# A change to a kernel

A Trainium2 kernel in raw Bass for eight cores. Each change is traced through the code before it is run; then its result is given, and at the end why.

## The inputs

From the reference program:

~~~python
kernel_name = 'mk_flamingo_gated_d2_seqx_r8_ea9c28'
~~~

The reference program's inputs, by name, type and shape, before any split over the cores:

~~~text
x: float32 [4, 256, 256]
ctx_1024: float32 [4, 256, 128]
g_xattn: float32 [2]
g_ffn: float32 [2]
L0_xattn_in_proj_w: float32 [256, 128]
L0_xattn_conv_w: float32 [256, 4]
L0_xattn_conv_b: float32 [256]
L0_xattn_x_proj_w: float32 [40, 256]
L0_xattn_dt_proj_w: float32 [256, 8]
L0_xattn_dt_proj_b: float32 [256]
L0_xattn_A_log: float32 [256, 16]
L0_xattn_D: float32 [256]
L0_ffn_gate_w: float32 [14, 256]
L0_ffn_cls_w: float32 [14, 256]
L0_ffn_extra_scale: float32 [14]
L0_ffn_extra_bias: float32 [14]
L0_ffn_wg: float32 [14, 176, 256]
L0_ffn_wu: float32 [14, 176, 256]
L0_ffn_wd: float32 [14, 256, 176]
L0_ffn_sg: float32 [352, 256]
L0_ffn_su: float32 [352, 256]
L0_ffn_sd: float32 [256, 352]
L1_xattn_in_proj_w: float32 [256, 128]
L1_xattn_conv_w: float32 [256, 1, 4]
L1_xattn_conv_b: float32 [256]
L1_xattn_x_proj_w: float32 [40, 256]
L1_xattn_dt_proj_w: float32 [256, 8]
L1_xattn_dt_proj_b: float32 [256]
L1_xattn_A_log: float32 [256, 16]
L1_xattn_D: float32 [256]
L1_ffn_router_w: float32 [16, 256]
L1_ffn_router_bias: float32 [16]
L1_ffn_Wu: float32 [16, 256, 128]
L1_ffn_Wg: float32 [16, 256, 128]
L1_ffn_Wd: float32 [16, 128, 256]
L1_ffn_Su: float32 [1, 256, 256]
L1_ffn_Sg: float32 [1, 256, 256]
L1_ffn_Sd: float32 [1, 256, 256]
~~~

## The kernel

This version passes the check below. Parts that the changes do not touch are left out, as marked.

~~~python
from contextlib import ExitStack
import concourse.bass as bass
from concourse import mybir
import numpy as np
F32 = mybir.dt.float32
BF16 = mybir.dt.bfloat16
F32R = mybir.dt.float32r
U32 = mybir.dt.uint32
ALU = mybir.AluOpType
ACT = mybir.ActivationFunctionType
AX_X = mybir.AxisListType.X
P = 128
CORES = 8
NB = 4
L = 256
D = 256
DCTX = 128
NH = D // P
OWN = L // NH
NS = 16
DR = 8
TAPS = 4
PAD = TAPS - 1
NQ = NS // 2
UNITS = 2 * NQ
GRP = 32
EXPERTS = (14, 16)
INTER = (176, 128)
SHARED = (352, 256)
PIECE = 256
HIDDEN = tuple(EXPERTS[y] * INTER[y] + SHARED[y] for y in range(2))
NP = tuple(HIDDEN[y] // PIECE for y in range(2))
# ... lines 33 to 38 left out
RW = (2 * EXPERTS[0], EXPERTS[1])
TOKENS = (NH, 1)
FFN = [(0, j, t) for j in range(NP[0] - 2) for t in range(NH)]
FFN += [(0, j, t) for t in range(NH) for j in range(NP[0] - 2, NP[0])]
FFN += [(1, j, 0) for j in range(NP[1])]
FIRST = (0, NP[0] * NH)
BY_TILE = (0, NP[0] - 2, NP[0] - 1)
CHUNKS = D // P
# ... lines 47 to 55 left out
ROW, ROWCOLS = columns((("gates", 4), ("keep", NH), ("scale0", EXPERTS[0]), ("bias0", EXPERTS[0]),
                        ("bias1", EXPERTS[1])))
LAST_UNIT = NQ - 1
# ... lines 59 to 65 left out
HID_PLACES = 4
EARLY_PLACES = 6
DOWN_SPLITS = [(1, j) for j in range(NP[1])]
SPLIT_AT = (3, 6, 9, 12, 15, 18)
LAST_SPLIT, LATE_SPLIT_AT = 6, {1: 7, 2: 8}
EARLY_DOWNS, DOWN_SLOTS = 2, (19, 19)
UNWEIGHED = (0, 1)
# ... lines 73 to 82 stand in the diff
def parts_of(i):
    y, j, t = FFN[i]
    if j in BY_TILE:
        return [(blk, slice(t * P, (t + 1) * P), slice(blk * P, (blk + 1) * P)) for blk in range(CHUNKS)]
    return [(t, slice(0, L), slice(0, L))]
def segments(y, j):
    out, f = [], j * PIECE
    while f < (j + 1) * PIECE:
        if f < SHARED[y]:
            e, end = EXPERTS[y], SHARED[y]
        else:
            e = (f - SHARED[y]) // INTER[y]
            end = SHARED[y] + (e + 1) * INTER[y]
        end = min(end, (j + 1) * PIECE)
        out.append((f - j * PIECE, end - j * PIECE, e))
        f = end
    return out
def order():
    o = []
    o.extend([("brep", 0), ("brep", 1), ("crep", 0), ("decay", 0), ("prep", 1), ("bmul", 0)])
    for g in range(NQ):
# ... lines 104 to 116 left out
        if g + 1 < NQ:
            o.append(("crep", g + 1))
        if g >= 2:
            o.append(("sum", g - 2))
# ... lines 121 to 131 stand in the diff
    for j, k in enumerate(SPLIT_AT):
        slots.setdefault(k, []).extend([("hi", (1, j)), ("lo", (1, j))])
    for j in range(EARLY_DOWNS):
        slots.setdefault(DOWN_SLOTS[j], []).extend([("down_hi", (1, j)), ("down_lo", (1, j))])
    def ffn(y):
        n = NP[y] * TOKENS[y]
        def turn(steps):
            for m in steps:
                if 0 <= m < n:
                    o.extend([("turn_hid", FIRST[y] + m), ("hid_out", FIRST[y] + m)])
        def low(steps):
# ... lines 143 to 151 stand in the diff
            turned = (k - TURN_LAG,) if y else ()
# ... lines 153 to 160 stand in the diff
            elif y == 0:
                o.append(("x_first", 0))
            if k == 0:
                o.append(("logits", y))
            if k < n:
                o.append(("tanh", i))
            turn(turned)
# ... lines 168 to 174 stand in the diff
                o.append(("exp", y))
            if k == 0:
                o.append(("logits_out", y))
            for m in hidden:
# ... lines 179 to 184 left out
                if m < n:
                    o.append(("hidden", FIRST[y] + m))
                    if y == 0 and m in BY_VECTOR:
                        o.append(("weigh", m))
# ... lines 189 to 195 stand in the diff
                o.append(("exp", y))
            o.extend([("down", FIRST[y] + m) for m in down if 0 <= m < n])
            if y == 0:
                o.extend(slots.get(k, []))
# ... lines 200 to 207 left out
    o.extend([("own", 1), ("z_own", 1), ("gate", 1), ("turn_y", 1), ("renorm", 1), ("turn_x", 1), ("x_parts", 1)])
    ffn(1)
    o.append(("add_ffn", 1))
    return o
# ... lines 212 to 218 stand in the diff
        def ps(name, cols=512, on=stack):
            return on.enter_context(nc.psum_tensor(name, [P, cols], F32))
        def sem(name):
            return stack.enter_context(nc.semaphore(name))
# ... lines 223 to 228 left out
        row = sb("row", [P, ROWCOLS])
# ... lines 230 to 244 left out
        down_hi = sb("down_hi", [P, DOWN_PLACES, 2 * D], F32R)
        du = sb("du", [P, 2, NH, L])
# ... lines 247 to 252 stand in the diff
        mv = sb("mv", [P, NORMS, 2])
        rstd = sb("rstd", [P, NORMS])
# ... lines 255 to 257 left out
        z_normed = sb("z_normed", [P, NH, D])
        z_silu = sb("z_silu", [P, NH, L])
        gated = sb("gated", [P, NH, L])
        z_pick = sb("z_pick", [P, NH, OWN])
        z_acc = sb("z_acc", [P, NH, OWN])
        xn_next = sb("xn_next", [P, NH, L])
# ... lines 264 to 271 stand in the diff
        r_e = sb("r_e", [P, NH, NS])
        r_one = sb("r_one", [P, NH])
# ... lines 274 to 279 left out
        hid = sb("hid", [P, HID_PLACES, PIECE])
        hid_hi = sb("hid_hi", [P, 2, 2, P], F32R)
        hid_lo = sb("hid_lo", [P, 2, 2, P], F32R)
        with ExitStack() as early:
# ... lines 284 to 290 left out
            rest = sb("rest", [P, 2, L], on=early)
# ... lines 292 to 299 left out
        ps_t = ps("ps_t")
        ps_out = [ps(f"ps_out{t}") for t in range(NH)]
# ... lines 302 to 304 left out
        conv_s = [sem(f"conv_loaded{y}") for y in range(2)]
        ctx_s = [sem(f"ctx_loaded{y}") for y in range(2)]
# ... lines 307 to 313 stand in the diff
        stored = sem("stored")
        const_set = sem("const_set")
        shared_set = sem("shared_set")
# ... lines 317 to 331 left out
        proj_copied = sem("proj_copied")
# ... lines 333 to 346 left out
        skip_ready = sem("skip_ready")
        brep_psum = sem("brep_psum")
        crep_psum = sem("crep_psum")
        c_copied = sem("c_copied")
# ... lines 351 to 389 left out
        cw_ready = sem("cw_ready")
        wide_hi_done = sem("wide_hi_done")
        wide_lo_done = sem("wide_lo_done")
        gu_psum = sem("gu_psum")
        tanh_done = sem("tanh_done")
# ... lines 395 to 406 stand in the diff
        hid_t_ready = sem("hid_t_ready")
        hid_lo_ready = sem("hid_lo_ready")
# ... lines 409 to 425 left out
        def flat(a):
            return a.rearrange("p a b -> p (a b)")
# ... lines 428 to 435 left out
        def gu_bank(i):
            return ps_gu[i % GU_BANKS] if i < FIRST[1] else (*ps_gu, ps_b)[(i - FIRST[1]) % (GU_BANKS + 1)]
        def gu_before(i):
            return i - GU_BANKS if i < FIRST[1] + GU_BANKS else i - GU_BANKS - 1
# ... lines 440 to 446 stand in the diff
            return (ps_x, ps_t)[t]
# ... lines 448 to 456 stand in the diff
            return ps_x if FFN[i][:2] in DOWN_SPLITS and i % 2 else ps_t
        def hid_before(i):
            return next((m for m in reversed(range(FIRST[1], i)) if hid_bank(m) is hid_bank(i)), None)
        def pool_weighted(g):
            return g + 1 if g < LAST_UNIT - 1 else g + 2
        def wait_weighted(eng, g):
            eng.wait_ge(weighted_by_pool, pool_weighted(g))
            if g == LAST_UNIT:
                eng.wait_ge(weighted_by_vector, 1)
        def state_read(g):
            return (summed, g + 1) if g < NQ else (acc_done, g - NQ + 1)
        def halve_conv(eng, ops, y):
            eng.wait_ge(conv_s[y], 16)
            ops.tensor_scalar(flat(conv_half[:, y]), conv_col(y, "conv"), 0.5, None, ALU.mult).then_inc(conv_halved[y], 1)
        def softplus_rest(eng, ops, y):
            eng.wait_ge(sp_round, y + 1)
            ops.tensor_tensor(sp_q[:, y], sp_w[:, y], sp_q[:, y], ALU.subtract).then_inc(sp_rest, 1)
# ... lines 474 to 479 stand in the diff
            ops.tensor_tensor(bstack[3 * GRP:, y], rest[3 * GRP:, y], bstack[3 * GRP:, y],
                              ALU.subtract).then_inc(b_split, 1)
        def softplus_parts(y):
            return [slice(h * L, (h + 1) * L) for h in range(NH)] if y == 0 else [slice(0, NH * L)]
        def unit(g):
            return state[:, g % STATES].rearrange("p (h i l) -> p h i l", h=NH, i=2)
        def cmul(eng, ops, g, halves):
            c = c_now[:, g % 2].rearrange("p (i l) -> p i l", i=2).unsqueeze(1)
            eng.wait_ge(c_copied, g + 1)
            if g == LAST_UNIT:
                eng.wait_ge(scan_half, 1)
            else:
                eng.wait_ge(scan_done, g + 1)
# ... lines 493 to 497 left out
        def _(sp):
            def load(to, src, signal):
                sp.dma_start(to, src).then_inc(signal, 16)
# ... lines 501 to 511 left out
            load(pack[1][:], pack_in[1], pack_s[1])
            load(const[:], const_in, const_s)
            for j in range(EARLY_PLACES):
# ... lines 515 to 523 stand in the diff
            sp.wait_ge(a_exp, 2)
            sp.wait_ge(skip_ready, 2)
            for j in range(EARLY_PLACES, NP[0]):
# ... lines 527 to 535 stand in the diff
        @block.gpsimd
        def _(pool):
# ... lines 538 to 540 left out
            nc.gpsimd.memset(minus_half[:], -0.5)
            nc.gpsimd.memset(cw3[:], 0.0)
# ... lines 543 to 549 stand in the diff
                pool.wait_ge(wide_hi_done, j + 1)
# ... lines 551 to 560 stand in the diff
                if n == EARLY_DOWNS:
                    pool.wait_ge(cw_ready, 2)
                pool.wait_ge(down_hi_done, n + 1)
                nc.gpsimd.tensor_tensor(down_lo[:, j], down_w[:, j], down_hi[:, n % DOWN_PLACES].bitcast(F32),
                                        ALU.subtract).then_inc(down_lo_done, 1)
            def weigh_u(y):
                pool.wait_ge(pack_s[y], 16)
                pool.wait_ge(u_ready, NH * (y + 1))
                for h in range(NH):
                    ins = nc.gpsimd.tensor_scalar(skip[:, y, h], u[:, y, h], pk(y, "D")[:, h:h + 1], None, ALU.mult)
                ins.then_inc(skip_ready, 1)
# ... lines 572 to 580 left out
            weigh_u(0)
            for t in range(NH):
# ... lines 583 to 590 stand in the diff
                ins.then_inc(weighted_by_pool, 1)
                wait_weighted(pool, g)
                if g == NQ:
                    pool.sem_inc(acc_done, 1)
                else:
                    pool.wait_ge(acc_done, g - NQ)
                    nc.gpsimd.tensor_tensor(acc[:], acc[:], own, ALU.add).then_inc(acc_done, 1)
            for what, arg in steps:
# ... lines 599 to 612 left out
                    lo(arg[1])
                elif what == "down_lo":
# ... lines 615 to 626 stand in the diff
                elif what == "z_own":
                    for t in range(NH):
                        inverse_std(Z_NORM[1] + t)
        @block.scalar
        def _(act):
            def copy(to, src):
                return nc.scalar.activation(to, src, ACT.Identity)
            def hi(j):
                act.wait_ge(raw_s[1][j], 16)
                act.wait_ge(gu_psum, NH * (j + 1))
                copy(wide_hl[:, j, 1], wide_raw[:, j, 0]).then_inc(wide_hi_done, 1)
            def high_down(y, j):
# ... lines 639 to 642 left out
                else:
                    before = DOWN_SPLITS[n - DOWN_PLACES]
                    act.wait_ge(down_done, max(i for i, step in enumerate(FFN) if step[:2] == before) + 1)
                copy(down_hi[:, n % DOWN_PLACES], down_w[:, j]).then_inc(down_hi_done, 1)
# ... lines 647 to 691 left out
            def half_decays(g, h):
# ... lines 693 to 696 left out
                for i in range(2):
                    n = h * NS + 2 * (g - NQ) + i
                    ins = nc.scalar.activation(ps_x[:, i * L + 1:(i + 1) * L], delta[:, 1, h, 1:L], ACT.Exp,
                                               scale=a_neg[:, 1, n:n + 1])
                ins.then_inc(decay_ready, 1)
            def decays(g):
# ... lines 703 to 706 left out
                wait(act, scan_done, g - 1)
                for h in range(NH):
                    for i in range(2):
                        o, n = (h * 2 + i) * L, h * NS + 2 * g + i
                        ins = nc.scalar.activation(ps_decay[g % 2][:, o + 1:o + L], delta[:, 0, h, 1:L], ACT.Exp,
                                                   scale=a_neg[:, 0, n:n + 1])
# ... lines 713 to 723 stand in the diff
                    half_decays(*arg)
                elif what == "hi":
# ... lines 726 to 737 left out
                elif what == "dt":
                    dt_in(1)
                    copy(sp_w[:, 0], dt_bank(1)[:]).then_inc(dt_taken, 1)
                elif what == "dt_exp":
                    dt_exp_of(1)
                elif what == "z_norm":
                    act.wait_ge(z_shifted, NH)
                    for t in range(NH):
                        ins = nc.scalar.activation(z_normed[:, t], x[:, t], ACT.Identity, bias=z_shift[:, 0, t:t + 1],
# ... lines 747 to 763 left out
                elif what == "x_parts":
# ... lines 765 to 768 left out
                    for t in range(TOKENS[arg]):
                        act.wait_ge(xn_psum, NH * arg + t + 1)
                        copy(xn_next[:, :, t * P:(t + 1) * P], turned(t)).then_inc(xn_next_ready, 1)
                elif what == "scores":
                    if arg == 0:
                        ne = EXPERTS[0]
# ... lines 775 to 777 left out
                elif what == "exp":
                    nt, ne = TOKENS[arg], EXPERTS[arg]
                    act.wait_ge(router_exp_in, arg + 1)
                    nc.scalar.activation(r_e[:, 0:nt, 0:ne], r_a[:, 0:nt, 0:ne], ACT.Exp).then_inc(router_exp, 1)
                elif what == "tanh":
                    act.wait_ge(gu_psum, arg + 1)
                    wait(act, hid_done, arg + 1 - HIDS)
                    nc.scalar.activation(th[:, arg % HIDS], gu_bank(arg)[:, 0:PIECE], ACT.Tanh,
                                         scale=0.5).then_inc(tanh_done, 1)
                elif what == "hid_out":
                    act.wait_ge(hid_psum, turned_before(arg) + 1)
                    act.wait_ge(down_done, arg - 1)
# ... lines 790 to 803 stand in the diff
                pe.wait_ge(conv_s[y], 16)
                pe.wait_ge(ctx_s[y], 16)
# ... lines 806 to 808 left out
            def proj(y):
                pe.wait_ge(pack_s[y], 16)
                for h in range(NH):
                    pe.wait_ge(u_ready, NH * y + h + 1)
                    mm = pe.matmul(proj_bank(y)[:, 0:L], pk(y, "xp")[:, h * P:(h + 1) * P], u[:, y, h],
                                   start=(h == 0), stop=(h == 1))
                mm.then_inc(xdbl_psum, 1)
            def dt(y):
                pe.wait_ge(xdt_ready, y + 1)
                if y:
                    pe.wait_ge(proj_copied, 2)
                for h in range(NH):
                    mm = pe.matmul(dt_bank(y)[:, h * L:(h + 1) * L], pk(y, "w_dt")[0:DR + 1, h * P:(h + 1) * P],
                                   xdt[0:DR + 1, y], start=True, stop=True)
                mm.then_inc(dt_psum, 1)
# ... lines 824 to 834 left out
            def rep(bank, g, first, part, done):
                n = part.stop - part.start
                for i in range(2):
                    col = first + 2 * (g % NQ) + i
                    mm = pe.matmul(bank[:, i * n:(i + 1) * n], sel[:, col:col + 1].broadcast_to([P, P]),
                                   bstack[:, g // NQ, part], start=True, stop=True)
                mm.then_inc(done, 1)
            def add_up(g):
                if g == 0:
                    pe.wait_ge(const_s, 16)
                    pe.wait_ge(dt_taken, 1)
                    pe.wait_ge(skip_ready, 1)
                    pe.matmul(ps_out[0][:], ident, flat(skip[:, 0]), start=True, stop=False)
                if g == LAST_UNIT:
                    for n, h in enumerate(reversed(range(NH))):
                        pe.wait_ge(pair_added, n + 1)
                        mm = pe.matmul(ps_out[0][:, h * L:(h + 1) * L], ident, unit(g)[:, h, 0], start=False,
                                       stop=(h == 0))
                elif g == LAST_UNIT - 1:
                    for h in range(NH):
                        pe.wait_ge(weighted_by_pool, g + 1 + h)
                        for i in range(2):
                            mm = pe.matmul(ps_out[0][:, h * L:(h + 1) * L], ident, unit(g)[:, h, i], start=False,
                                           stop=False)
                else:
                    wait_weighted(pe, g)
# ... lines 861 to 873 stand in the diff
                mm.then_inc(done, 1)
            def turn_x(y, t):
                pe.wait_ge(normed_done, NH * y + t + 1)
                turn(turn_bank(t), [normed[:, t, d * P:(d + 1) * P] for d in range(NH)], xn_psum)
            for what, arg in steps:
                if what == "brep":
                    pe.wait_ge(b_split, arg // NQ + 1)
                    if arg == 0:
                        pe.wait_ge(sel_s, 16)
                    wait(pe, dbu_done, arg - 1 if arg < NQ else halves_done(arg, 0))
                    rep(b_bank(arg), arg, 0, slice(0, L), brep_psum)
                elif what == "crep":
                    if arg == 0:
# ... lines 887 to 896 stand in the diff
                    proj(1)
                elif what == "dt":
# ... lines 899 to 915 left out
                elif what == "logits":
                    pe.wait_ge(xn_next_ready, NH * arg + TOKENS[arg])
                    for t in range(TOKENS[arg]):
                        for d in range(NH):
                            mm = pe.matmul(logits_bank(arg)[:, t * 32:t * 32 + RW[arg]], xn_next[:, d, t * P:(t + 1) * P],
                                           router_w[arg][:, d], start=(d == 0), stop=(d == 1))
                    mm.then_inc(logits_psum, 1)
                elif what == "gate_up":
                    y, j, t = FFN[arg]
                    wait(pe, hid_done, gu_before(arg) + 1)
                    if y == 0:
# ... lines 927 to 929 left out
                        for blk, tokens, cols in parts_of(arg):
                            if tokens.stop == L:
                                pe.wait_ge(xn_next_ready, NH)
                            for side in range(2):
                                out_cols = slice(side * PIECE + cols.start, side * PIECE + cols.stop)
                                for d in range(NH):
                                    first = (d * 2 + side) * PIECE + blk * P
# ... lines 937 to 953 left out
                elif what == "turn_hid":
# ... lines 955 to 959 left out
                    for blk in range(2):
                        mm = pe.transpose(hid_bank(arg)[:, blk * P:(blk + 1) * P], hid[:, arg % HID_PLACES, blk * P:(blk + 1) * P],
                                          ident)
                    mm.then_inc(hid_psum, 1)
                elif what == "down":
                    y, j, t = FFN[arg]
                    pe.wait_ge(down_s[j], 16 * (y + 1))
                    if y == 0:
# ... lines 968 to 973 left out
                        for blk, tokens, cols in parts_of(arg):
                            for tile in range(tokens.start // P, tokens.stop // P):
                                at = cols.start + tile * P - tokens.start
                                mm = pe.matmul(ps_out[tile][:, 0:D], hid[:, arg % HID_PLACES, at:at + P],
# ... lines 978 to 988 left out
                    for k, (left, right) in enumerate(parts):
                        if k == 2:
                            pe.wait_ge(hid_lo_ready, splits_before(arg) + 1)
                        for blk in range(2):
                            mm = pe.matmul(ps_out[t][:, 0:D], left[:, arg % 2, blk], right[:, blk * D:(blk + 1) * D],
                                           start=(j == 0 and k == blk == 0),
                                           stop=(j == NP[y] - 1 and k == len(parts) - 1 and blk == 1))
                    mm.then_inc(down_done, 1)
                elif what == "cw_turn":
                    pe.wait_ge(cw_ready, 1)
                    pe.wait_ge(shared_set, NH)
# ... lines 1000 to 1016 stand in the diff
                dve.wait_ge(conv_halved[y], 1)
                for n, k in enumerate(reversed(range(PAD))):
                    for h in range(NH):
# ... lines 1020 to 1023 left out
                        nc.vector.scalar_tensor_tensor(out=xc[:, y, h], in0=in_bank(y, h)[:, k:k + L],
                                                       scalar=conv_half[:, y, h, k:k + 1], in1=xc[:, y, h],
                                                       op0=ALU.mult, op1=ALU.add).then_inc(tap_done[h], 1)
            def silu_conv(y):
                for h in range(NH):
                    dve.wait_ge(conv_tanh, NH * y + h + 1)
                    nc.vector.scalar_tensor_tensor(out=u[:, y, h], in0=v_th[:, y, h * L:(h + 1) * L], scalar=1.0,
                                                   in1=xc[:, y, h], op0=ALU.add, op1=ALU.mult).then_inc(u_ready, 1)
# ... lines 1032 to 1250 left out
            def rank(y):
                nt, ne = TOKENS[y], EXPERTS[y]
# ... lines 1253 to 1255 left out
                total, mk = r_sum[:, 0:nt], mask[:, 0:nt, 0:ne]
# ... lines 1257 to 1261 left out
                for t in range(nt):
                    ins = nc.vector.max(top[:, t], r_a[:, t, 0:ne])
                chain(ins)
                hold()
                for t in range(nt):
                    ins = nc.vector.max_index(top_i[:, t], top[:, t], r_a[:, t, 0:ne])
                chain(ins)
                chain(nc.vector.tensor_copy(top_f[:, 0:nt], top_i[:, 0:nt]))
                for place, to in ((0, mk), (1, a)):
                    ins = nc.vector.tensor_tensor(to, wide(iota[:, 0:ne]),
                                                  top_f[:, 0:nt, place:place + 1].broadcast_to([P, nt, ne]), ALU.is_equal)
                chain(ins)
                chain(nc.vector.tensor_tensor(mk, mk, a, ALU.add))
                if y == 0:
# ... lines 1276 to 1287 stand in the diff
                    chain(nc.vector.reciprocal(total, total))
                    nc.vector.scalar_tensor_tensor(out=cw[:, :, 0:ne], in0=e, scalar=0.5, in1=over(y, total), op0=ALU.mult,
                                                   op1=ALU.mult).then_inc(cw_ready, 1)
            def hidden(i):
# ... lines 1292 to 1294 left out
                if y == 0:
                    wait(dve, down_done, i + 1 - HID_PLACES)
# ... lines 1297 to 1302 left out
                if j:
                    dve.wait_ge(cw_ready, y + 1)
                wait(dve, hid_psum, turned_before(i) + 1 - HID_PLACES)
                for f0, f1, e in segments(y, j):
                    ins = nc.vector.scalar_tensor_tensor(out=to[:, f0:f1], in0=up[:, f0:f1], scalar=cw[:, 0, e:e + 1],
                                                         in1=th[:, i % HIDS, f0:f1], op0=ALU.mult, op1=ALU.mult)
# ... lines 1309 to 1315 stand in the diff
                if what == "bmul":
                    dve.wait_ge(du_ready, 1)
# ... lines 1318 to 1321 left out
                    nc.vector.tensor_tensor(unit(arg), du[:, 0].unsqueeze(2).broadcast_to([P, NH, 2, L]),
                                            b.unsqueeze(1).broadcast_to([P, NH, 2, L]), ALU.mult).then_inc(dbu_done, 1)
                elif what == "scan":
# ... lines 1325 to 1327 left out
                    if arg == LAST_UNIT:
                        half = NH * L
                        nc.vector.tensor_tensor_scan(s[:, 0:half], a[:, 0:half], s[:, 0:half], 0.0, ALU.mult,
                                                     ALU.add).then_inc(scan_half, 1)
                        nc.vector.tensor_tensor_scan(s[:, half:], a[:, half:], s[:, half:], 0.0, ALU.mult,
                                                     ALU.add).then_inc(scan_done, 1)
# ... lines 1334 to 1385 left out
                elif what == "silu":
                    dve.wait_ge(tanh_done, arg + 1)
                    nc.vector.scalar_tensor_tensor(out=th[:, arg % HIDS], in0=th[:, arg % HIDS], scalar=1.0,
                                                   in1=gu_bank(arg)[:, 0:PIECE], op0=ALU.add,
                                                   op1=ALU.mult).then_inc(silu_done, 1)
                elif what == "hidden":
# ... lines 1392 to 1401 stand in the diff
                                            flat(hid_hi[:, arg % 2]).bitcast(F32), ALU.subtract).then_inc(hid_lo_ready, 1)
                elif what == "add_ffn":
                    dve.wait_ge(down_done, len(FFN))
                    nc.vector.scalar_tensor_tensor(out=x_own[:], in0=ps_out[0][:, 0:D], scalar=gate_f[:, 3:4],
                                                   in1=x_own[:], op0=ALU.mult, op1=ALU.add).then_inc(x_added, 1)
def kernel(**inp):
# ... lines 1408 to 1436 left out
    f1 = lambda n: v[f"L1_ffn_{n}"]
    flat = lambda a: a.transpose(1, 0, 2).reshape(D, -1)
    wide1, down1 = expert_weights(
# ... lines 1440 to 1453 stand in the diff
    def of_core(core):
        b, half = divmod(core, NH)
# ... lines 1456 to 1461 left out
        arrays = {**shared, **{n: np.ascontiguousarray(a) for n, a in own.items()}}
        return {n + "_in": a for n, a in arrays.items()}
    per_core = [of_core(c) for c in range(CORES)]
# ... lines 1465 to 1473 stand in the diff
~~~

## The check

Each version is built for the chip and then run in the instruction-level simulator with its race detector on. The run must end, and the outputs must be finite and agree with the reference within bounds. A version can fail by a data race, a semaphore race, a deadlock, NaN or inf, wrong values, a read of memory that it has not written, or a refusal by the build. The simulator fills memory that was never written with NaN and refuses most reads of bytes that still belong to an earlier tile.

## Change 1, to the kernel above

~~~diff
--- before.py
+++ after.py
@@ -73,10 +73,11 @@
 BY_VECTOR = (19, 20, 21)
 BY_POOL = tuple(i for i in range(NP[0] * NH) if i not in UNWEIGHED + BY_VECTOR)
 CW_STEP = 3
-CW_FIRST = {7: 5, 19: 18}
-CW_AT = {4: 2, 5: 3, 6: 4, 19: 19, 20: 20, 21: 21}
-CW_AT.update({k: k - 1 for k in range(7, 19)})
-SCAN_STEP, CREP_STEP = 3, 5
+WEIGH_FIRST = {7: 5, 19: 18}
+WEIGH_AT = {4: 2, 5: 3, 6: 4, 19: 19, 20: 20, 21: 21}
+WEIGH_AT.update({k: k - 1 for k in range(7, 19)})
+CW_PLACES = 4
+SCAN_STEP = 3
 DOWN_PLACES = 6
 def splits_before(i):
     return sum(1 for y, j, _ in FFN[:i] if (y, j) in DOWN_SPLITS)
@@ -121,11 +122,10 @@
     o.extend([("sum", NQ - 2), ("late", 0), ("sum", NQ - 1)])
     o.extend([("gate", 0), ("rest", 1), ("turn_y", 0), ("renorm", 0), ("turn_x", 0), ("x_parts", 0)])
     o.append(("skip", 1))
-    slots, reps, creps = {}, {}, {}
+    slots, reps = {}, {}
     for p in range(NQ):
         k = SCAN_STEP + 2 * p
         reps[k] = [("brep", NQ + p)]
-        creps[max(k + 1, CREP_STEP)] = [("crep", NQ + p), ("ccopy", NQ + p)]
         for h in range(NH):
             slots.setdefault(k + h, []).extend([("half_decay", (NQ + p, h)), ("half_scan", (NQ + p, h))])
         slots.setdefault(k + 2, []).append(("cmul", NQ + p))
@@ -143,9 +143,7 @@
             o.extend([("hid_low", FIRST[y] + m) for m in steps if 0 <= m < n and FFN[FIRST[y] + m][:2] in DOWN_SPLITS])
         def cw_out(m):
             if m is not None:
-                o.append(("cw_rep", m))
-                if m in BY_POOL:
-                    o.extend([("cw_copy", m), ("weigh", m)])
+                o.append(("weigh" if m in BY_POOL else "cw_place", m))
         for k in range(max(DOWN_AT[y]) + 1):
             i = FIRST[y] + k
             hidden = HIDDEN_AT.get(k, (k - HIDDEN_LAG[y],)) if y else (k,)
@@ -153,8 +151,7 @@
             down = DOWN_AT[y].get(k, (k - DOWN_LAG[y],))
             if k < n:
                 if y == 0:
-                    o.extend(creps.get(k, []))
-                    cw_out(CW_FIRST.get(k))
+                    cw_out(WEIGH_FIRST.get(k))
                 o.append(("gate_up", i))
                 if y == 0:
                     o.extend(reps.get(k, []))
@@ -168,7 +165,7 @@
             if y == 0:
                 if k == CW_STEP:
                     o.append(("cw_turn", 0))
-                cw_out(CW_AT.get(k))
+                cw_out(WEIGH_AT.get(k))
             if k == TOKENS[y]:
                 o.append(("rank", y))
             if k == TOKENS[y] - 1 and k:
@@ -189,7 +186,6 @@
             if y and k == n - 1:
                 o.append(("silu", i))
             if y == 0 and k == 2:
-                o.append(("cw_rest", 0))
                 o.append(("delta_u", 1))
             low(turned)
             if k == 0 and TOKENS[y] == 1:
@@ -212,7 +208,7 @@
 def wait(eng, sem, value):
     if value > 0:
         eng.wait_ge(sem, value)
-def build(nc, x_in, ctx_in, conv_in, pack_in, wide_in, down_in, row_in, const_in, sel_in, expert_in, out):
+def build(nc, x_in, ctx_in, conv_in, pack_in, wide_in, down_in, row_in, const_in, sel_in, cw_far, c_far, out):
     with ExitStack() as stack:
         def sb(name, shape, dt=F32, on=stack):
             return on.enter_context(nc.sbuf_tensor(name, shape, dt))
@@ -247,6 +243,7 @@
         skip = sb("skip", [P, 2, NH, L])
         state = sb("state", [P, STATES, NH * 2 * L])
         c_now = sb("c_now", [P, 2, 2 * L])
+        c_more = sb("c_more", [P, 2, 2 * L])
         acc = sb("acc", [P, NH, 2, OWN])
         acc_sum = sb("acc_sum", [P, NH, OWN])
         stat = sb("stat", [P, NORMS, 6])
@@ -264,8 +261,7 @@
         xn_hi = sb("xn_hi", [P, NH, OWN], F32R)
         xn_lo = sb("xn_lo", [P, NH, OWN], F32R)
         cw = sb("cw", [P, 1, EXPERTS[1] + 1])
-        cw_t = sb("cw_t", [P, L], BF16)
-        expert = sb("expert", [P, NP[0] * CHUNKS * P], BF16)
+        cw_t = sb("cw_t", [GRP // 2, L])
         lg = sb("lg", [P, NH, 32])
         r_a = sb("r_a", [P, NH, NS])
         r_b = sb("r_b", [P, NH, NS])
@@ -307,7 +303,10 @@
         row_s = sem("row_loaded")
         const_s = sem("const_loaded")
         sel_s = sem("sel_loaded")
-        expert_s = sem("expert_loaded")
+        c_stored = sem("c_stored")
+        c_s = [sem(f"c_spread{n}") for n in range(2)]
+        cw_stored = sem("cw_stored")
+        cw_s = [sem(f"cw_spread{n}") for n in range(CW_PLACES)]
         x_s = sem("x_loaded")
         raw_s = [[sem(f"raw{y}_loaded{j}") for j in range(NP[y])] for y in range(2)]
         down_s = [sem(f"down_loaded{j}") for j in range(NP[0])]
@@ -395,12 +394,8 @@
         silu_done = sem("silu_done")
         hid_done = sem("hid_done")
         cw_psum = sem("cw_psum")
-        cw_high = sem("cw_high")
-        cw_rest_done = sem("cw_rest_done")
-        cw_mid = sem("cw_mid")
-        cw_split = sem("cw_split")
-        cw_rep_psum = sem("cw_rep_psum")
-        cw_copied = sem("cw_copied")
+        cw_turned = sem("cw_turned")
+        cw_placed = sem("cw_placed")
         hid_by_pool = sem("hid_weighed_by_pool")
         hid_by_vector = sem("hid_weighed_by_vector")
         hid_psum = sem("hid_psum")
@@ -440,7 +435,7 @@
         def b_bank(g):
             return (ps_b, ps_x)[g % 2] if g < NQ else ps_b
         def c_bank(g):
-            return ps_out[1][:, 0:2 * L] if g < NQ else ps_t[:, 2 * OWN:4 * OWN]
+            return ps_out[1][:, 0:2 * L]
         def halves_done(g, h):
             return NQ + NH * (g - NQ) + h
         def turn_bank(t):
@@ -448,9 +443,19 @@
         def turned(t):
             return turn_bank(t)[:, 0:D].rearrange("p (d n) -> p d n", d=NH)
         cw_bank = ps_t[:, 0:L]
-        cw_now, cw_rest, cw3 = z_normed, z_silu, z_pick
-        def cw_group(t, a, b):
-            return cw3[:, t, GRP:].rearrange("p (r c) -> p r c", c=GRP)[:, :, a:b]
+        cw_now, cw3 = (z_normed[:, 0], z_normed[:, 1], z_silu[:, 0], z_silu[:, 1]), z_pick
+        def cw_parts(i):
+            j, out = FFN[i][1], []
+            for blk, tokens, cols in parts_of(i):
+                for f0, f1, e in segments(0, j):
+                    f0, f1 = max(f0, blk * P) - blk * P, min(f1, (blk + 1) * P) - blk * P
+                    if f0 < f1:
+                        out.append((slice(f0, f1), cols, e, tokens))
+            return out
+        def cw_place(i):
+            return (i - UNWEIGHED[-1] - 1) % CW_PLACES
+        def cw_spread(i):
+            return 16 * sum(len(cw_parts(m)) for m in range(UNWEIGHED[-1] + 1, i + 1) if cw_place(m) == cw_place(i))
         def turned_before(i):
             return i - FIRST[1]
         def hid_bank(i):
@@ -474,6 +479,8 @@
         def less_high(eng, ops, y):
             eng.wait_ge(b_high, y + 1)
             eng.wait_ge(proj_copied, y + 1)
+            if y:
+                eng.wait_ge(c_stored, 16)
             ops.tensor_tensor(rest[2 * GRP:, y], rest[2 * GRP:, y], bstack[2 * GRP:, y], ALU.subtract).then_inc(b_rest, 1)
         def less_mid(eng, ops, y):
             eng.wait_ge(b_mid, y + 1)
@@ -515,9 +522,16 @@
                 raw(0, j)
             for j in range(NP[0]):
                 down(0, j)
-            load(expert[:], expert_in, expert_s)
             for j in range(EARLY_PLACES):
                 raw(1, j)
+            sp.wait_ge(proj_copied, 2)
+            sp.dma_start(c_far, rest[2 * GRP + NS:3 * GRP, 1, OWN:L]).then_inc(c_stored, 16)
+            sp.wait_ge(c_stored, 16)
+            for n, place in enumerate((c_more, c_now)):
+                if n:
+                    wait_weighted(sp, LAST_UNIT)
+                half = c_far[n * NQ:(n + 1) * NQ].rearrange("n l -> (n l)").unsqueeze(0).broadcast_to([P, NQ * OWN])
+                sp.dma_start(place[:].rearrange("p a b -> p (a b)"), half).then_inc(c_s[n], 16)
             sp.wait_ge(u_ready, 2 * NH)
             sp.wait_ge(dt_psum, 2)
             sp.wait_ge(b_split, 2)
@@ -527,9 +541,22 @@
                 raw(0, j)
             for j in range(EARLY_PLACES, NP[1]):
                 raw(1, j)
-            for j in range(NP[1]):
+            def down_next(j):
                 sp.wait_ge(down_done, NH * (j + 1))
                 down(1, j)
+            sp.wait_ge(cw_turned, 1)
+            sp.dma_start(cw_far, cw_t[:]).then_inc(cw_stored, 16)
+            sp.wait_ge(cw_stored, 16)
+            for i in range(UNWEIGHED[-1] + 1, FIRST[1]):
+                if i % 2 and i >= 7:
+                    down_next((i - 7) // 2)
+                before = i - CW_PLACES
+                if before in BY_POOL:
+                    sp.wait_ge(hid_by_pool, BY_POOL.index(before) + 1)
+                for rows, cols, e, tokens in cw_parts(i):
+                    weights = cw_far[e:e + 1, tokens].broadcast_to([rows.stop - rows.start, tokens.stop - tokens.start])
+                    sp.dma_start(cw_now[cw_place(i)][rows, cols], weights).then_inc(cw_s[cw_place(i)], 16)
+            down_next(NP[1] - 1)
             sp.wait_ge(x_added, NH + 1)
             sp.dma_start(out, x_own[:]).then_inc(stored, 16)
             sp.wait_ge(stored, 16)
@@ -543,7 +570,7 @@
             nc.gpsimd.memset(cw[:, :, EXPERTS[1]:], 0.5).then_inc(const_set, 1)
             pool.wait_ge(const_set, 1)
             for t in range(NH):
-                nc.gpsimd.memset(cw_group(t, EXPERTS[0], EXPERTS[0] + 1), 0.5).then_inc(shared_set, 1)
+                nc.gpsimd.memset(cw3[:, t, EXPERTS[0]:EXPERTS[0] + 1], 0.5).then_inc(shared_set, 1)
             def lo(j):
                 if j == LAST_SPLIT:
                     pool.wait_ge(acc_whole, 1)
@@ -551,10 +578,9 @@
                 nc.gpsimd.tensor_tensor(wide_hl[:, j, 0], wide_raw[:, j, 0], wide_hl[:, j, 1].bitcast(F32),
                                         ALU.subtract).then_inc(wide_lo_done, 1)
             def weigh_hidden(i):
-                n = BY_POOL.index(i)
                 pool.wait_ge(hid_done, i + 1)
-                pool.wait_ge(cw_copied, n + 1)
-                nc.gpsimd.tensor_tensor(hid[:, i % HID_PLACES], hid[:, i % HID_PLACES], cw_now[:, n % 2],
+                pool.wait_ge(cw_s[cw_place(i)], cw_spread(i))
+                nc.gpsimd.tensor_tensor(hid[:, i % HID_PLACES], hid[:, i % HID_PLACES], cw_now[cw_place(i)],
                                         ALU.mult).then_inc(hid_by_pool, 1)
             def low_down(y, j):
                 n = DOWN_SPLITS.index((y, j))
@@ -583,8 +609,9 @@
                 inverse_std(Z_NORM[0] + t)
             def cmul_own(g):
                 own = unit(g)[:, :, :, OWN:L]
-                c = c_now[:, g % 2, 0:2 * OWN].rearrange("p (i l) -> p i l", i=2)
-                pool.wait_ge(c_copied, g + 1)
+                half, n = divmod(g - NQ, NQ // 2)
+                c = flat((c_more, c_now)[half])[:, n * 2 * OWN:(n + 1) * 2 * OWN].rearrange("p (i l) -> p i l", i=2)
+                pool.wait_ge(c_s[half], 16)
                 pool.wait_ge(scan_done, halves_done(g + 1, 0))
                 ins = nc.gpsimd.tensor_tensor(acc[:] if g == NQ else own, own,
                                               c.unsqueeze(1).broadcast_to([P, NH, 2, OWN]), ALU.mult)
@@ -615,12 +642,6 @@
                     low_down(*arg)
                 elif what == "weigh" and arg in BY_POOL:
                     weigh_hidden(arg)
-                elif what == "cw_turn":
-                    pool.wait_ge(skip_ready, 2)
-                    pool.wait_ge(cw_mid, 1)
-                    nc.gpsimd.tensor_tensor(cw_t[3 * GRP:], cw_rest[3 * GRP:, 0], cw_t[3 * GRP:],
-                                            ALU.subtract).then_inc(cw_split, 1)
-                    pool.wait_ge(cw_split, 1)
                 elif what == "renorm":
                     for t in range(TOKENS[arg]):
                         inverse_std(X_NORM[arg] + t)
@@ -713,11 +734,10 @@
                 ins.then_inc(decay_ready, 1)
             for what, arg in steps:
                 if what == "ccopy":
-                    cols = 2 * L if arg < NQ else 2 * OWN
                     act.wait_ge(crep_psum, arg + 1)
                     if arg >= 2:
                         wait_weighted(act, arg - 2)
-                    copy(c_now[:, arg % 2, 0:cols], c_bank(arg)).then_inc(c_copied, 1)
+                    copy(c_now[:, arg % 2], c_bank(arg)).then_inc(c_copied, 1)
                 elif what == "decay":
                     decays(arg)
                 elif what == "half_decay":
@@ -790,14 +810,12 @@
                     copy(flat(hid_hi[:, arg % 2]), hid_bank(arg)[:, 0:2 * P]).then_inc(hid_t_ready, 1)
                 elif what == "cw_turn":
                     act.wait_ge(cw_psum, 1)
-                    copy(cw_t[:], cw_bank).then_inc(cw_high, 1)
-                    act.wait_ge(cw_rest_done, 1)
-                    copy(cw_t[2 * GRP:], cw_rest[2 * GRP:, 0]).then_inc(cw_mid, 1)
-                elif what == "cw_copy":
-                    n = BY_POOL.index(arg)
-                    act.wait_ge(cw_rep_psum, arg - 1)
-                    wait(act, hid_by_pool, n - 1)
-                    copy(cw_now[:, n % 2], cw_bank).then_inc(cw_copied, 1)
+                    copy(cw_t[:], cw_bank[0:GRP // 2]).then_inc(cw_turned, 1)
+                elif what == "cw_place":
+                    n = BY_VECTOR.index(arg)
+                    act.wait_ge(cw_s[cw_place(arg)], cw_spread(arg))
+                    wait(act, hid_by_vector, n)
+                    copy(cw_bank, cw_now[cw_place(arg)]).then_inc(cw_placed, 1)
         @block.tensor
         def _(pe):
             def in_proj(y):
@@ -861,13 +879,6 @@
                     for i in range(2):
                         mm = pe.matmul(ps_out[0][:], ident, unit(g)[:, :, i], start=False, stop=False)
                 mm.then_inc(summed, 1)
-            copies = [0]
-            reps = [0]
-            def cw_taken():
-                if reps[0] in BY_VECTOR:
-                    pe.wait_ge(hid_by_vector, BY_VECTOR.index(reps[0]) + 1)
-                elif reps[0]:
-                    pe.wait_ge(cw_copied, BY_POOL.index(reps[0]) + 1)
             def turn(bank, tiles, done):
                 for n, tile in enumerate(tiles):
                     mm = pe.transpose(bank[:, n * P:(n + 1) * P], tile, ident)
@@ -887,10 +898,7 @@
                         pe.wait_ge(b_split, 1)
                     else:
                         pe.wait_ge(c_copied, arg)
-                    if arg >= NQ:
-                        cw_taken()
-                    rep(c_bank(arg), arg, NS, slice(0, L) if arg < NQ else slice(OWN, L), crep_psum)
-                    copies[0] = arg + 1
+                    rep(c_bank(arg), arg, NS, slice(0, L), crep_psum)
                 elif what == "sum":
                     add_up(arg)
                 elif what == "prep":
@@ -1000,17 +1008,6 @@
                     for t in range(NH):
                         mm = pe.transpose(cw_bank[:, t * P:(t + 1) * P], cw3[:, t], ident)
                     mm.then_inc(cw_psum, 1)
-                elif what == "cw_rep":
-                    pe.wait_ge(cw_split, 1)
-                    pe.wait_ge(expert_s, 16)
-                    pe.wait_ge(c_copied, copies[0])
-                    cw_taken()
-                    j = FFN[arg][1]
-                    for blk, tokens, cols in parts_of(arg):
-                        first = (j * CHUNKS + blk) * P
-                        mm = pe.matmul(cw_bank[:, cols], expert[:, first:first + P], cw_t[:, tokens], start=True, stop=True)
-                    mm.then_inc(cw_rep_psum, 1)
-                    reps[0] = arg
         @block.vector
         def _(dve):
             def conv(y):
@@ -1276,12 +1273,8 @@
                     chain(nc.vector.scalar_tensor_tensor(out=e, in0=e, scalar=0.5, in1=wide(row_of("scale0")),
                                                          op0=ALU.mult, op1=ALU.mult))
                     dve.wait_ge(shared_set, NH)
-                    for t in range(NH):
-                        three = [P, 3, ne]
-                        ins = nc.vector.scalar_tensor_tensor(out=cw_group(t, 0, ne), in0=e[:, t].unsqueeze(1).broadcast_to(three),
-                                                             scalar=0.5, in1=mk[:, t].unsqueeze(1).broadcast_to(three),
-                                                             op0=ALU.add, op1=ALU.mult)
-                    ins.then_inc(cw_ready, 1)
+                    nc.vector.scalar_tensor_tensor(out=cw3[:, :, 0:ne], in0=e, scalar=0.5, in1=mk, op0=ALU.add,
+                                                   op1=ALU.mult).then_inc(cw_ready, 1)
                 else:
                     chain(nc.vector.tensor_tensor(e, e, mk, ALU.mult))
                     chain(nc.vector.tensor_reduce(total, e, AX_X, ALU.add))
@@ -1309,7 +1302,7 @@
                 ins.then_inc(hid_done, 1)
             def weigh_hidden(i):
                 dve.wait_ge(hid_done, i + 1)
-                dve.wait_ge(cw_rep_psum, i - 1)
+                dve.wait_ge(cw_placed, BY_VECTOR.index(i) + 1)
                 nc.vector.tensor_tensor(hid[:, i % HID_PLACES], hid[:, i % HID_PLACES], cw_bank,
                                         ALU.mult).then_inc(hid_by_vector, 1)
             for what, arg in steps:
@@ -1392,10 +1385,6 @@
                     hidden(arg)
                 elif what == "weigh" and arg in BY_VECTOR:
                     weigh_hidden(arg)
-                elif what == "cw_rest":
-                    dve.wait_ge(cw_high, 1)
-                    nc.vector.tensor_tensor(cw_rest[2 * GRP:, 0], cw_bank[2 * GRP:], cw_t[2 * GRP:],
-                                            ALU.subtract).then_inc(cw_rest_done, 1)
                 elif what == "hid_low":
                     dve.wait_ge(hid_t_ready, turned_before(arg) + 1)
                     nc.vector.tensor_tensor(flat(hid_lo[:, arg % 2]), hid_bank(arg)[:, 0:2 * P],
@@ -1440,14 +1429,12 @@
         np.concatenate([f1("Su")[0], flat(f1("Wu"))], 1), np.concatenate([f1("Sg")[0], flat(f1("Wg"))], 1),
         np.concatenate([f1("Sd")[0], f1("Wd").reshape(-1, D)], 0))
     row = np.arange(P) % GRP
-    owner = np.concatenate([np.full(f1 - f0, e) for j in range(NP[0]) for f0, f1, e in segments(0, j)])
     shared = {
         "conv0": conv_weights(0), "conv1": conv_weights(1), "pack0": packed(0), "pack1": packed(1),
         "wide0": wide0, "wide1": wide1, "down0": down0, "down1": down1,
         "const": np.concatenate([np.eye(P, dtype=np.float32), np.tile(np.arange(NS, dtype=np.float32), (P, 1)),
                                  halves(np.concatenate([f("cls_w"), f("gate_w")], 0).T).reshape(P, -1),
                                  halves(f1("router_w").T).reshape(P, -1)], 1),
-        "expert": ((np.arange(P)[:, None] >= GRP) & (row[:, None] == owner[None, :])).astype(ml_dtypes.bfloat16),
         "sel": ((np.arange(P)[:, None] >= GRP) & (row[:, None] == np.arange(2 * NS)[None, :])).astype(ml_dtypes.bfloat16),
     }
     shared = {n: np.ascontiguousarray(a) for n, a in shared.items()}
@@ -1465,9 +1452,11 @@
     nc = _bacc.Bacc("TRN2", target_bir_lowering=False, num_devices=CORES)
     aps = {n: nc.dram_tensor(n, a.shape, _mybir.dt.from_np(a.dtype), kind="ExternalInput").ap()
            for n, a in per_core[0].items()}
+    cw_far = nc.dram_tensor("cw_far", (GRP // 2, L), _mybir.dt.float32, kind="Internal").ap()
+    c_far = nc.dram_tensor("c_far", (NS, OWN), _mybir.dt.float32, kind="Internal").ap()
     out = nc.dram_tensor("out", (P, D), _mybir.dt.float32, kind="ExternalOutput").ap()
     layers = lambda n: [aps[f"{n}{y}_in"] for y in range(2)]
     build(nc, aps["x_in"], aps["ctx_in"], layers("conv"), layers("pack"), layers("wide"), layers("down"), aps["row_in"],
-          aps["const_in"], aps["sel_in"], aps["expert_in"], out)
+          aps["const_in"], aps["sel_in"], cw_far, c_far, out)
     got = _run(nc, per_core, core_ids=list(range(CORES))).results
     return np.concatenate([got[c]["out"] for c in range(CORES)], 0).reshape(NB, L, D)
~~~

### Trace

1. Hunks in order.
- Constants: CW_FIRST and CW_AT become WEIGH_FIRST and WEIGH_AT, CW_PLACES = 4, CREP_STEP dropped.
- order(): layer-1 "crep"/"ccopy" gone; cw_out emits "weigh" (pool) or "cw_place" (vector items); "cw_rest" gone.
- build(): expert_in replaced by DRAM cw_far (16,256) and c_far (16,128).
- Buffers: c_more added, expert removed, cw_t now [16,256] F32.
- Semaphores: c_stored, c_s[2], cw_stored, cw_s[4], cw_turned, cw_placed replace seven.
- c_bank only ps_out[1]; cw_now is four tiles over z_normed/z_silu; cw_parts, cw_place, cw_spread are new.
- less_high waits c_stored for y=1.
- SP: stores C, spreads it to c_more and c_now, later stores cw_t and spreads weights, interleaved with down(1,j).
- Pool: shared column memset, weigh_hidden, cmul_own; pool cw_turn gone.
- Act: ccopy, cw_turn, cw_place. PE: cw_taken and cw_rep gone. DVE: rank writes one cw3 group, weigh_hidden waits cw_placed.
- Host: expert dropped, two Internal tensors.

2. Space. NP[0] = (14·176+352)/256 = 11. Expert gave back 11·2·128·2 = 5632 B; c_more takes 2·512·4 = 4096 B; cw_t goes from 512 to 1024 B. The net is 1024 B less. Seven semaphores leave and ten arrive, a growth of three.

3. C values. `rest[2 * GRP + NS:3 * GRP, 1, OWN:L]` is partitions 80..95, 128 columns, matching c_far (16,128). The old matmul chose rows from GRP on with `row == col`, col = NS + 2p + i, so C's row n sits at 16+n of each 32-row group from row 32 on; 80+n agrees. Does rest hold the unsplit values then? SP waits `proj_copied` 2; less_high reads rest after the same semaphore and subtracts the high part only after `c_stored` 16 for y=1. Thus the DMA reads the full fp32 value and the overwrite is ordered. The proj copy itself is left out.

4. Can the c_stored wait hang? Before the store SP passes only early loads and proj_copied. The body of raw is left out, but the early raw loads stood ahead of the b_split wait before too, and the printed hunk adds no wait there. c_stored follows at once and does not depend on the later wait_weighted. rest belongs to the early stack; its reuse comes after SP's waits, which follow c_stored.

5. c_far read: `sp.wait_ge(c_stored, 16)` precedes it. Eight rows flattened are 1024 values, broadcast to 128 partitions; c_more and c_now are 2·512 = 1024 each. For g=8: half 0, n 0, columns 0..255, states 0,1. For g=11: n 3, columns 768..1023, states 6,7. For g=12: half 1, n 0, states 8,9; g=15 gives 14,15. These match n = 2(g−NQ)+i in half_decays.

6. Is c_now overwritten while layer 0 reads it? wait_weighted(sp, 7) asks weighted_by_pool ≥ 9 and weighted_by_vector ≥ 1. pool_weighted(6)=8 and (7)=9, so unit 6 in slot 0 and Pool's part of unit 7 in slot 1 are read. ccopy 6 and 7 wrote before those reads through c_copied. No later ccopy exists. cmul_own increments from 10 on, and its readers wait c_s, so 9 cannot be met by a stray increment. Layer-1 halves 0 use c_more, which nothing else touches.

7. SP now halts at that wait before raw(0,6..10). Does layer 0's scan need these? gate_up follows "x_parts", after "sum" LAST_UNIT, so no circle arises.

8. Router weights. cw3 is cleared whole, column 14 set to 0.5, columns 0..13 written with (e+0.5)·mk on [P,2,14], after shared_set. PE transposes each tile into cw_bank; rows 0..15 are e = 0..15. `copy(cw_t[:], cw_bank[0:GRP // 2])` takes 16 rows by 256 tokens. cw_turned then cw_stored order the DRAM round trip.

9. cw_parts. i=2: j=1, t=0: blk 0, all tokens; piece 1 is 256..511, shared until 352, so segment 0..96 is e=14 and 96..256 is e=0; clipped rows 0..96 and 96..128. i=3, blk 1: rows 0..128 of e=0. i=21 is (10,1), BY_TILE: tokens 128..255, two 128-column blocks. Every row and column is covered; source and destination shapes agree, the same mapping as the removed expert matmul.

10. Places and counts. place = (i−2)%4. i=2..5 fill new places; i=6 waits BY_POOL.index(2)+1 = 1, i=21 waits hid_by_pool 16 for item 17. hid_by_pool(i−4) implies the pool's wait on cw_spread(i−4) is over, so increments for i cannot meet it. cw_spread asks for the full sum on that place, so two DMAs on one semaphore cannot satisfy it partially; the Trainium skill's DMA page says only the full count means all data landed. Items 19, 20, 21 use places 1, 2, 3, with no later writer in the loop.

11. First writes to z_normed/z_silu: are layer-0 readers finished? cw_turned follows cw_psum, cw_ready, the router and x_parts, which follow "gate" 0. The layer-1 write, of z_silu, comes in the z step of the order, whose x input follows layer 0's downs; down waits on weighed hid (its lines are left out), and those reads precede it.

12. Deadlock in the SP loop. i=7 waits down_done 2; hidden(7) itself waits down_done 4, so weigh 7 could not be due earlier. i=13: down_done 8 against hidden(13)'s 10. i=21: 16 against 18. Final: 18, reached without further SP work for downs 0..17. down_hi at step 19 for j=0,1 needs loads made at i=7 and 9. Act's cw_place 19 needs DMA 19, hence weigh 15 and down_done 14, both of earlier steps. Cw_place 20 needs hid_by_vector 1; the removed cw_rep had PE wait for the same.

13. PSUM ps_t. After cw_turn the printed lines leave only act writing cw_bank and DVE reading it: cw_placed orders write to read, hid_by_vector n orders read to the next write. Act's earlier read of cw_bank precedes through cw_turned and the DMAs. PE's next ps_t use is layer 1, after the downs. Act's write is fp32, and DVE has one PSUM input, both legal.

14. Order coverage: pool items 2,3,4 at 4,5,6; 5 at 7 first; 6..17 at 7..18; 18 at 19. All 17 appear in BY_POOL order. Removed pool waits skip_ready and cw_mid guarded the dropped cw_t subtraction.

15. Does `flat((c_more, c_now)[half])` rearrange a tensor handle, not a slice? Tensor handles are described with rearrange, so this seems accepted; it is the least certain spelling.

16. Forecast: no fault found. The riskiest access is the DMA into c_now while layer 0 finishes, closed by `wait_weighted(sp, LAST_UNIT)`; next the reuse of weight places, closed by `sp.wait_ge(hid_by_pool, BY_POOL.index(before) + 1)`. The version should pass, with some doubt left in unseen z and down lines.

Verdict before the run: it passes the check (chance of passing: 80 in 100).

### Result

The version passed the check. It also gave the right result on a Trainium2 chip.

## Why change 1 passed

A near version failed with a data race:

~~~text
PsumBankConflict: PSUM bank conflict (core 0): Activation READ(ps_t) and the earlier PE WRITE(ps_t) both use PSUM bank 3, partitions 0-31, and nothing orders them: the earlier instruction is PE instruction #133 and engine Activation is only synchronized with PE instructions through #123.
Prior Instruction I-1063 :  PE Matmult out=[dt.float32@ps_t_set+384:[[512, 128], [1, 128]]] in=[dt.bfloat16@bstack_set+384:[[512, 128], [1, 128]], dt.bfloat16@sel_set+17:[[32, 128], [0, 128]]] start_tensor_calc=True stop_tensor_calc=True tile_size=(128, 128) tile_position=(0, 0)  update:S[crep_psum]++1
[cut]
~~~

From that version to this one (the hunks that bear on the fault; 9 others are left out):

~~~diff
--- before.py
+++ after.py
@@ -123,9 +123,8 @@
     o.extend([("gate", 0), ("rest", 1), ("turn_y", 0), ("renorm", 0), ("turn_x", 0), ("x_parts", 0)])
     o.append(("skip", 1))
-    slots, reps, creps = {}, {}, {}
+    slots, reps = {}, {}
     for p in range(NQ):
         k = SCAN_STEP + 2 * p
         reps[k] = [("brep", NQ + p)]
-        creps[max(k + 1, CREP_STEP)] = [("crep", NQ + p), ("ccopy", NQ + p)]
         for h in range(NH):
             slots.setdefault(k + h, []).extend([("half_decay", (NQ + p, h)), ("half_scan", (NQ + p, h))])
@@ -153,5 +152,4 @@
             if k < n:
                 if y == 0:
-                    o.extend(creps.get(k, []))
                     cw_out(WEIGH_FIRST.get(k))
                 o.append(("gate_up", i))
@@ -435,5 +436,5 @@
             return (ps_b, ps_x)[g % 2] if g < NQ else ps_b
         def c_bank(g):
-            return ps_out[1][:, 0:2 * L] if g < NQ else ps_t[:, 2 * OWN:4 * OWN]
+            return ps_out[1][:, 0:2 * L]
         def halves_done(g, h):
             return NQ + NH * (g - NQ) + h
@@ -888,5 +899,5 @@
                     else:
                         pe.wait_ge(c_copied, arg)
-                    rep(c_bank(arg), arg, NS, slice(0, L) if arg < NQ else slice(OWN, L), crep_psum)
+                    rep(c_bank(arg), arg, NS, slice(0, L), crep_psum)
                 elif what == "sum":
                     add_up(arg)
~~~

Most fragile place: PSUM bank ps_t. The router weights are transposed into `cw_bank = ps_t[:, 0:L]`, and Activation reads them in "cw_turn" after `act.wait_ge(cw_psum, 1)`. That wait covers PE only up to the transposes.

The near version still had `c_bank` return `ps_t[:, 2 * OWN:4 * OWN]` for layer 1, so "crep" wrote columns 256..511 of the same bank. The message's matmul is g = 8, i = 1: sel+17 = NS + 1, bstack+384 = L + OWN, ps_t+384 = 256 + 128. It is PE #133, while Activation is synchronized only through #123. The message as printed here, which is cut, names no second instruction id; the reader is likely `copy(cw_t[:], cw_bank[0:GRP // 2])`. That "crep" waits `c_copied`, which says nothing about this read. Disjoint columns do not help: the rule, from the message and the Trainium skill's PSUM page, is bank by quadrant.

In the kernel before the change, the "cw_rep" at step 4 made PE wait `cw_split`, after these reads and before the "crep" of step 5. Those waits went with the replication.

The passing version removes the writer: `return ps_out[1][:, 0:2 * L]`, no `creps`, and C spread by DMA from c_far.

The trace in hindsight. The forecast was right. Step 13 decided it: after the transposes, Activation and DVE take turns on cw_bank by `cw_placed` and `hid_by_vector`, and no printed PE write enters ps_t before layer 1. It did not say that the dropped "crep" used the other half of the same bank, the fault the near version shows; step 16 ranked the c_now DMA as riskiest instead.

Steps 3, 4 and 11 rested partly on left-out lines (the proj copy, the body of raw, the z and down lines), and step 15 on a guess about `flat`. The result settles for the simulator's run the reuse of rest, z_normed and z_silu, and that the build accepts the rearrange; the chip run gave the right result.

To carry over. When a handoff is replaced and its waits go, list every other writer of the same PSUM bank, other columns included, and check that each is still ordered with the readers that those waits used to cover.
